# A change to a kernel

A Trainium2 kernel in raw Bass. Each change is traced through the code before it is run; then its result is given, and at the end why.

## The inputs

From the reference program:

~~~python
kernel_name = 'mk_dlrm_tower_d1_rec_r8_07d3df'
~~~

The reference program's inputs, by name, type and shape:

~~~text
dense_ctx: float32 [512, 16]
ids: int32 [512, 27]
tbl_0: float32 [1250, 128]
tbl_1: float32 [125000, 128]
tbl_2: float32 [1000, 128]
tbl_3: float32 [1000, 128]
tbl_4: float32 [12500, 128]
tbl_5: float32 [1250, 128]
tbl_6: float32 [1250, 128]
tbl_7: float32 [1250, 128]
tbl_8: float32 [12500, 128]
tbl_9: float32 [1250, 128]
tbl_10: float32 [1250, 128]
tbl_11: float32 [12500, 128]
tbl_12: float32 [1000, 128]
tbl_13: float32 [1250, 128]
tbl_14: float32 [12500, 128]
tbl_15: float32 [12500, 128]
tbl_16: float32 [1000, 128]
tbl_17: float32 [1000, 128]
tbl_18: float32 [12500, 128]
tbl_19: float32 [1000, 128]
tbl_20: float32 [12500, 128]
tbl_21: float32 [12500, 128]
tbl_22: float32 [1250, 128]
tbl_23: float32 [1250, 128]
tbl_24: float32 [1000, 128]
tbl_25: float32 [1000, 128]
tbl_26: float32 [1250, 128]
W_top1: float32 [367, 512]
b_top1: float32 [512]
W_top2: float32 [512, 256]
b_top2: float32 [256]
W_top3: float32 [256, 1]
~~~

## The kernel

This version passes the check below.

~~~python
import concourse.bass as bass
import concourse.mybir as mybir
from contextlib import ExitStack
F32 = mybir.dt.float32
F32R = mybir.dt.float32r
I32 = mybir.dt.int32
I16 = mybir.dt.int16
ALU = mybir.AluOpType
ACT = mybir.ActivationFunctionType
P = 128
BATCH, D, DENSE = 512, 128, 16
H1, H2 = 512, 256
ROWS = [1250, 125000, 1000, 1000, 12500, 1250, 1250, 1250, 12500, 1250, 1250, 12500, 1000, 1250,
        12500, 12500, 1000, 1000, 12500, 1000, 12500, 12500, 1250, 1250, 1000, 1000, 1250]
NF = len(ROWS)
BLOCKS = BATCH // P
TP = P
NS = 12
SMALL = ([f for f in range(NF) if ROWS[f] == 1000] + [f for f in range(NF) if ROWS[f] == 1250])[:NS]
BIG = [f for f in range(NF) if f not in SMALL]
ORDER = BIG + SMALL[-1:] + SMALL[:-1]
NB = len(BIG)
SLOT = [ORDER.index(f) for f in SMALL]
COLS = [slice(0, BATCH)] * (NS - 1) + [slice(2 * P, BATCH)]
WIDTH = [cols.stop - cols.start for cols in COLS]
CHUNKS = [-(-ROWS[f] // TP) for f in SMALL]
MAXCH = max(CHUNKS)
PIECES = [[(0, 2), (2, 4), (4, CHUNKS[t])] if t == 0 else [(0, CHUNKS[t])] for t in range(NS)]
PIECE0 = [sum(len(p) for p in PIECES[:t]) for t in range(NS)]
HI_OF = [[PIECE0[t] + 1 + [first <= ch < end for first, end in PIECES[t]].index(True) for ch in range(CHUNKS[t])]
         for t in range(NS)]
RUN = 4
RUNS = [[(r, min(r + RUN, b)) for a, b in PIECES[t] for r in range(a, b, RUN)] for t in range(NS)]
RUNS_DONE = [sum(len(runs) for runs in RUNS[:t + 1]) for t in range(NS)]
RUN_OF = [n for n, run in enumerate(run for t in range(NS) for run in RUNS[t]) for _ in range(*run)]
KINDS = sorted(set(CHUNKS))
DONE = [sum(CHUNKS[:t + 1]) for t in range(NS)]
BYACT = [1, 2] * (NS // 2)
ACT_HOTS = [sum(BYACT[:t]) for t in range(NS)]
DVE_HOTS = [sum(CHUNKS[:t]) - ACT_HOTS[t] for t in range(NS)]
LO = 2
LOS = [[(a, min(a + LO, CHUNKS[t])) for a in range(0, CHUNKS[t], LO)] for t in range(NS)]
LOS_DONE = [sum(len(los) for los in LOS[:t]) for t in range(NS)]
LOWAT = [[min(a + 1, CHUNKS[t] - BYACT[t] - 1) for a, _ in LOS[t]] for t in range(NS)]
RAWS, SPLITS, HOTS, EBANKS = 4, 3, 16, 3
GROUP = 4
GATHERED = [NB + 1] * 2 + [NB] * 2
GROUPS = [[list(range(q, min(q + GROUP, GATHERED[c]))) for q in range(0, GATHERED[c], GROUP)]
          for c in range(BLOCKS)]
NG = len(GROUPS[0])
BEFORE = {2: (0, 0), 4: (0, 1), 5: (0, 2), 7: (0, 3), 8: (1, 0), 9: (1, 1), 10: (1, 2)}
LAST = NS - 1
EMB_USES = ([use for t in range(LAST) for use in ([BEFORE[t]] if t in BEFORE else []) + [t]]
            + [(1, 3), (2, 0), LAST, (2, 1), "z0", (2, 2), "z1", (2, 3), (3, 0), "z2", (3, 1), (3, 2), (3, 3), "z3"])
DVE_COPIES = [(2, NG - 1), (3, NG - 1)]
USE = {what: n for n, what in enumerate(EMB_USES)}
BLOCK_USES = [USE[LAST - 1] + 1, USE[1, NG - 1] + 1] + [max(USE[c, NG - 1], USE[LAST]) + 1 for c in (2, 3)]
ND = NF - 1
FOLDS = ND // 2
NPAIR = FOLDS * NF
ZW = NPAIR + DENSE
KCH = [(k, min(P, ZW - k)) for k in range(0, ZW, P)]
LANES = 32
QUADS = P // LANES
GCOLS = LANES // 2 * ND
def pair_rows():
    rows = []
    for k in range(FOLDS):
        for p in range(NF):
            a, b = (p, k + 1) if p <= k else (NF - 1 - p, NF - 1 - k)
            i, j = sorted((ORDER[a], ORDER[b]))
            rows.append(j * (j - 1) // 2 + i)
    return rows + list(range(NPAIR, ZW))
def build(nc, ids, small_ids, small_tables, tables, dense, w1, b1, w2, b2, w3, out):
    ctx = ExitStack()
    with ctx:
        def sb(name, shape, dt=F32):
            return ctx.enter_context(nc.sbuf_tensor(name, shape, dt))
        def ps(name, shape):
            return ctx.enter_context(nc.psum_tensor(name, shape, F32))
        def sem(name):
            return ctx.enter_context(nc.semaphore(name))
        idx = sb("idx", [P, BLOCKS, NF], I32)
        sids = sb("sids", [TP, RAWS, BATCH], I16)
        raw = sb("raw", [TP, RAWS, MAXCH * D])
        hi = sb("hi", [TP, SPLITS, MAXCH * D], F32R)
        lo = sb("lo", [TP, SPLITS, MAXCH * D], F32R)
        hot = sb("hot", [TP, HOTS, BATCH], F32R)
        square = sb("square", [TP, 2, BATCH])
        negrow = sb("negrow", [TP, len(KINDS), MAXCH])
        rowid = sb("rowid", [TP, len(KINDS), MAXCH])
        ident = sb("ident", [P, P])
        upper = sb("upper", [P, FOLDS, NF])
        got = sb("got", [P, BLOCKS, NB + 1, D])
        et = sb("et", [P, BATCH, NF])
        dots = sb("dots", [P, ND, LANES])
        z = sb("z", [P, BLOCKS, ZW])
        zt = sb("zt", [P, len(KCH), P])
        h1t = sb("h1t", [P, H1 // P, P])
        h2t = sb("h2t", [P, H2 // P, P])
        y = sb("y", [1, P, BLOCKS])
        w1s = sb("w1s", [P, len(KCH), H1])
        w2s = sb("w2s", [P, H1 // P, H2])
        w3s = sb("w3s", [P, H2 // P])
        b1s = sb("b1s", [P, H1 // P])
        b2s = sb("b2s", [P, H2 // P])
        emb = [ps(f"emb{i}", [P, BATCH]) for i in range(EBANKS)]
        gram = ps("gram", [P, 2, 512])
        hid = [ps(f"hid{i}", [P, 2, 256]) for i in range(2)]
        tail = ps("tail", [P, 512])
        hid2 = [tail[:, 0:P], hid[0][:, 0, P:2 * P]]
        def group_views(c, g):
            slots = GROUPS[c][g]
            return (et[:, c * P:(c + 1) * P, slots[0]:slots[-1] + 1],
                    emb[USE[c, g] % EBANKS][:, 0:len(slots) * P].rearrange("p (q b) -> p b q", b=P))
        def uses_copied(engine, uses):
            by_dve = sum(what in DVE_COPIES for what in EMB_USES[:uses])
            zs = sum(isinstance(what, str) for what in EMB_USES[:uses])
            engine.wait_ge(emb_copied, uses - by_dve - zs)
            if by_dve:
                engine.wait_ge(emb_copied_dve, by_dve)
            if zs:
                engine.wait_ge(zt_copied, 2 * zs)
        def z_lines(c):
            return z[:, c, 0:NPAIR].rearrange("p (k i) -> p k i", i=NF)
        idx_in = sem("idx_in")
        table_in = [sem(f"table_in{n}") for n in range(sum(len(p) for p in PIECES))]
        sids_in = [sem(f"sids_in{t}") for t in range(NS)]
        dense_in = sem("dense_in")
        w1_in, w2_in, vec_in = sem("w1_in"), sem("w2_in"), sem("vec_in")
        filled, consts, rows_made = sem("filled"), sem("consts"), sem("rows_made")
        gram_cleared = sem("gram_cleared")
        hi_made, lo_made = sem("hi_made"), sem("lo_made")
        hot_made, act_hot_made, runs_used = sem("hot_made"), sem("act_hot_made"), sem("runs_used")
        squared, warmed = sem("squared"), sem("warmed")
        emb_full, emb_copied, emb_copied_dve = sem("emb_full"), sem("emb_copied"), sem("emb_copied_dve")
        gathered = [[sem(f"gathered{c}_{g}") for g in range(NG)] for c in range(BLOCKS)]
        gram_full, dots_made = sem("gram_full"), sem("dots_made")
        folded, z_made = sem("folded"), sem("z_made")
        zt_full, zt_copied = sem("zt_full"), sem("zt_copied")
        h1_full, h1_made = sem("h1_full"), sem("h1_made")
        h2_full, h2_made, h2_high_made = sem("h2_full"), sem("h2_made"), sem("h2_high_made")
        y_full, y_copied, y_out = sem("y_full"), sem("y_copied"), sem("y_out")
        block = ctx.enter_context(nc.Block())
        @block.sync
        def _(sp):
            sp.dma_start(idx[:, :, :], ids.rearrange("(p c) f -> p c f", c=BLOCKS)).then_inc(idx_in, 16)
            for t in range(NS):
                if t >= RAWS:
                    sp.wait_ge(runs_used, RUNS_DONE[t - RAWS])
                sp.dma_start(sids[:, t % RAWS, :], small_ids[t, :].partition_broadcast(TP)).then_inc(sids_in[t], 16)
                for n, (a, b) in enumerate(PIECES[t]):
                    sp.dma_start(raw[:, t % RAWS, a * D:b * D],
                                 small_tables[t][:, a * D:b * D]
                                 ).then_inc(table_in[PIECE0[t] + n], 16)
                if t == RAWS:
                    sp.dma_start(z[:, :, NPAIR:ZW], dense.rearrange("(p c) d -> p c d", c=BLOCKS)).then_inc(dense_in, 16)
                    sp.dma_start(w1s[:, :, :], w1.rearrange("(n p) m -> p n m", p=P)).then_inc(w1_in, 16)
                    sp.dma_start(w2s[:, :, :], w2.rearrange("(k p) m -> p k m", p=P)).then_inc(w2_in, 16)
                    sp.dma_start(w3s[:, :], w3).then_inc(vec_in, 16)
                    sp.dma_start(b1s[:, :], b1).then_inc(vec_in, 16)
                    sp.dma_start(b2s[:, :], b2).then_inc(vec_in, 16)
            sp.wait_ge(y_copied, BLOCKS)
            sp.dma_start(out.rearrange("b o -> o b"), y[:, :, :].rearrange("o p c -> o (p c)")).then_inc(y_out, 16)
            sp.wait_ge(y_out, 16)
        @block.gpsimd
        def _(pool):
            for n, ch in enumerate(KINDS):
                nc.gpsimd.iota(rowid[:, n, 0:ch], pattern=[[1, ch]], base=0, channel_multiplier=ch,
                               allow_small_or_imprecise_dtypes=True).then_inc(rows_made, 1)
                nc.gpsimd.iota(negrow[:, n, 0:ch], pattern=[[-1, ch]], base=0, channel_multiplier=-ch,
                               allow_small_or_imprecise_dtypes=True).then_inc(rows_made, 1)
            nc.gpsimd.memset(ident[:, :], 0.0).then_inc(filled, 1)
            nc.gpsimd.memset(upper[:, :, :], 0.0).then_inc(filled, 1)
            pool.wait_ge(filled, 2)
            nc.gpsimd.affine_select(out=ident[:, :], in_=ident[:, :], compare_op=ALU.not_equal, fill=1.0,
                                    base=0, pattern=[[-1, P]], channel_multiplier=1).then_inc(consts, 1)
            nc.gpsimd.affine_select(out=upper[:, :, :], in_=upper[:, :, :], compare_op=ALU.is_ge, fill=1.0,
                                    base=0, pattern=[[1, FOLDS], [-1, NF]], channel_multiplier=0).then_inc(consts, 1)
            pool.wait_ge(idx_in, 16)
            for c in range(BLOCKS):
                for g, slots in enumerate(GROUPS[c]):
                    for q in slots:
                        pool.indirect_dma_start(got[:, c, q, :], None, tables[ORDER[q]][:, :],
                                                bass.IndirectOffsetOnAxis(idx[:, c, ORDER[q]:ORDER[q] + 1], 0)
                                                ).then_inc(gathered[c][g], 16)
        @block.scalar
        def _(act):
            def split_high(t):
                if t >= SPLITS:
                    act.wait_ge(runs_used, RUNS_DONE[t - SPLITS])
                for n, (a, b) in enumerate(PIECES[t]):
                    act.wait_ge(table_in[PIECE0[t] + n], 16)
                    nc.scalar.activation(hi[:, t % SPLITS, a * D:b * D], raw[:, t % RAWS, a * D:b * D],
                                         ACT.Copy).then_inc(hi_made, 1)
            def copy_small(t):
                act.wait_ge(runs_used, RUNS_DONE[t])
                nc.scalar.activation(et[:, COLS[t], SLOT[t]], emb[USE[t] % EBANKS][:, 0:WIDTH[t]], ACT.Copy).then_inc(emb_copied, 1)
            def copy_group(c, g):
                act.wait_ge(emb_full, c * NG + g + 1)
                nc.scalar.activation(*group_views(c, g), ACT.Copy).then_inc(emb_copied, 1)
            def one_hots(t):
                act.wait_ge(sids_in[t], 16)
                for i in range(BYACT[t]):
                    ch, m = CHUNKS[t] - BYACT[t] + i, ACT_HOTS[t] + i
                    if m == 0:
                        act.wait_ge(warmed, 1)
                    if m >= 2:
                        act.wait_ge(act_hot_made, m - 1)
                    nc.scalar.activation(square[:, m % 2, 0:WIDTH[t]], sids[:, t % RAWS, COLS[t]], ACT.Square,
                                         bias=negrow[:, KINDS.index(CHUNKS[t]), ch:ch + 1]
                                         ).then_inc(squared, 1)
                for i in range(BYACT[t]):
                    n, m = DONE[t] - BYACT[t] + i, ACT_HOTS[t] + i
                    act.wait_ge(squared, m + 1)
                    if n >= HOTS:
                        act.wait_ge(runs_used, RUN_OF[n - HOTS] + 1)
                    nc.scalar.activation(hot[:, n % HOTS, 0:WIDTH[t]], square[:, m % 2, 0:WIDTH[t]], ACT.Relu,
                                         bias=1.0, scale=-1.0).then_inc(act_hot_made, 1)
            def fold_first(c):
                act.wait_ge(dots_made, 2 * c + 1)
                nc.scalar.activation(z_lines(c), dots[:, 0:FOLDS, 0:NF], ACT.Copy).then_inc(folded, 1)
            def relu_1(c, half):
                act.wait_ge(h1_full, 2 * c + half + 1)
                for i in range(2):
                    m = 2 * half + i
                    last = nc.scalar.activation(h1t[:, m, :], hid[half][:, i, 0:P], ACT.Relu,
                                                bias=b1s[:, m:m + 1])
                last.then_inc(h1_made, 1)
            def relu_2(c):
                act.wait_ge(h2_full, 2 * c + 1)
                nc.scalar.activation(h2t[:, 0, :], hid2[0], ACT.Relu, bias=b2s[:, 0:1]).then_inc(h2_made, 1)
            act.wait_ge(rows_made, 2 * len(KINDS))
            nc.scalar.activation(square[:, 0, 0:1], negrow[:, 0, 0:1], ACT.Square).then_inc(warmed, 1)
            split_high(0)
            one_hots(0)
            for t in range(LAST):
                split_high(t + 1)
                one_hots(t + 1)
                if t in BEFORE:
                    copy_group(*BEFORE[t])
                copy_small(t)
            act.wait_ge(vec_in, 48)
            copy_group(1, 3)
            copy_group(2, 0)
            fold_first(0)
            copy_small(LAST)
            copy_group(2, 1)
            relu_1(0, 0)
            relu_1(0, 1)
            fold_first(1)
            relu_2(0)
            copy_group(2, 2)
            relu_1(1, 0)
            relu_1(1, 1)
            relu_2(1)
            fold_first(2)
            copy_group(3, 0)
            copy_group(3, 1)
            relu_1(2, 0)
            copy_group(3, 2)
            relu_1(2, 1)
            relu_2(2)
            fold_first(3)
            relu_1(3, 0)
            relu_1(3, 1)
            relu_2(3)
        @block.vector
        def _(dve):
            nc.vector.memset(gram[:, :, :], 0.0).then_inc(gram_cleared, 1)
            dve.wait_ge(rows_made, 2 * len(KINDS))
            for t in range(NS):
                dve.wait_ge(sids_in[t], 16)
                for ch in range(CHUNKS[t] - BYACT[t]):
                    for n, (a, b) in enumerate(LOS[t]):
                        if ch == LOWAT[t][n]:
                            dve.wait_ge(hi_made, HI_OF[t][a])
                            nc.vector.tensor_tensor(
                                lo[:, t % SPLITS, a * D:b * D], raw[:, t % RAWS, a * D:b * D],
                                hi[:, t % SPLITS, a * D:b * D].bitcast(F32), ALU.subtract).then_inc(lo_made, 1)
                    n = DONE[t] - CHUNKS[t] + ch
                    if n >= HOTS:
                        dve.wait_ge(runs_used, RUN_OF[n - HOTS] + 1)
                    nc.vector.tensor_scalar(hot[:, n % HOTS, 0:WIDTH[t]], sids[:, t % RAWS, COLS[t]],
                                            rowid[:, KINDS.index(CHUNKS[t]), ch:ch + 1], None,
                                            ALU.is_equal).then_inc(hot_made, 1)
            def relu_2_high(c):
                dve.wait_ge(h2_full, 2 * c + 2)
                nc.vector.tensor_scalar(h2t[:, 1, :], hid2[1], b2s[:, 1:2], 0.0, ALU.add, ALU.max
                                        ).then_inc(h2_high_made, 1)
            def copy_last_group(c):
                dve.wait_ge(emb_full, (c + 1) * NG)
                nc.vector.tensor_copy(*group_views(c, NG - 1)).then_inc(emb_copied_dve, 1)
            def copy_y(c):
                dve.wait_ge(y_full, c + 1)
                nc.vector.tensor_copy(y[:, :, c], tail[0:1, H2:H2 + P]).then_inc(y_copied, 1)
            def make_z(c):
                dve.wait_ge(gram_full, c + 1)
                if c:
                    dve.wait_ge(z_made, c)
                    dve.wait_ge(folded, c)
                for a, b in ((0, FOLDS), (FOLDS, ND)):
                    nc.vector.transpose(
                        dots[:, a:b, :].rearrange("p j (h g) -> p j h g", h=2),
                        gram[:, :, 0:GCOLS].rearrange("p h (g j) -> p j h g", j=ND)[:, a:b]
                    ).then_inc(dots_made, 1)
                dve.wait_ge(dots_made, 2 * c + 2)
                dve.wait_ge(folded, c + 1)
                nc.vector.copy_predicated(z_lines(c), upper[:, :, :].bitcast(I32),
                                          dots[:, ND - 1:FOLDS - 1:-1, NF - 1::-1]).then_inc(z_made, 1)
            def copy_zt(c):
                dve.wait_ge(zt_full, c + 1)
                zbank = emb[USE[f"z{c}"] % EBANKS]
                full = len(KCH) - 1
                nc.vector.tensor_copy(zt[:, 0:full, :].rearrange("p n b -> p (n b)"),
                                      zbank[:, 0:full * P]).then_inc(zt_copied, 1)
                nc.vector.tensor_copy(zt[0:KCH[-1][1], full, :],
                                      zbank[0:KCH[-1][1], full * P:(full + 1) * P]).then_inc(zt_copied, 1)
            dve.wait_ge(consts, 2)
            dve.wait_ge(vec_in, 48)
            make_z(0)
            copy_zt(0)
            make_z(1)
            relu_2_high(0)
            copy_zt(1)
            copy_last_group(2)
            copy_y(0)
            relu_2_high(1)
            make_z(2)
            copy_y(1)
            copy_zt(2)
            copy_last_group(3)
            relu_2_high(2)
            make_z(3)
            copy_y(2)
            copy_zt(3)
            relu_2_high(3)
            copy_y(3)
        @block.tensor
        def _(pe):
            def look_up_run(t, run):
                a, b = RUNS[t][run]
                bank = emb[USE[t] % EBANKS][:, 0:WIDTH[t]]
                if run == 0 and USE[t] >= EBANKS:
                    uses_copied(pe, USE[t] - EBANKS + 1)
                pe.wait_ge(hi_made, HI_OF[t][a])
                for ch in range(a, b):
                    act_ch = ch - (CHUNKS[t] - BYACT[t])
                    if act_ch < 0:
                        pe.wait_ge(hot_made, DVE_HOTS[t] + ch + 1)
                    else:
                        pe.wait_ge(act_hot_made, ACT_HOTS[t] + act_ch + 1)
                    nc.tensor.matmul(bank, hi[:, t % SPLITS, ch * D:(ch + 1) * D],
                                     hot[:, (DONE[t] - CHUNKS[t] + ch) % HOTS, 0:WIDTH[t]],
                                     start=(ch == 0), stop=False)
                pe.wait_ge(lo_made, LOS_DONE[t] + -(-b // LO))
                for ch in range(a, b):
                    last = nc.tensor.matmul(bank, lo[:, t % SPLITS, ch * D:(ch + 1) * D],
                                            hot[:, (DONE[t] - CHUNKS[t] + ch) % HOTS, 0:WIDTH[t]],
                                            start=False, stop=(ch == CHUNKS[t] - 1))
                last.then_inc(runs_used, 1)
            def transpose_group(c, g):
                n = USE[c, g]
                pe.wait_ge(gathered[c][g], 16 * len(GROUPS[c][g]))
                if n >= EBANKS:
                    uses_copied(pe, n - EBANKS + 1)
                for i, q in enumerate(GROUPS[c][g]):
                    last = nc.tensor.transpose(emb[n % EBANKS][:, i * P:(i + 1) * P], got[:, c, q, :],
                                               ident[:, :])
                last.then_inc(emb_full, 1)
            def some_dots(c, quarter):
                if quarter == 0:
                    uses_copied(pe, BLOCK_USES[c])
                    if c:
                        pe.wait_ge(dots_made, 2 * c)
                for g in range(quarter * LANES // 4, (quarter + 1) * LANES // 4):
                    for s in range(QUADS):
                        b = c * P + s * LANES + g
                        last = nc.tensor.matmul(
                            gram[s * LANES:s * LANES + ND, g // 16, g % 16 * ND:(g % 16 + 1) * ND],
                            et[:, b, 0:ND], et[:, b, 1:NF], start=True, stop=True)
                if quarter == 3:
                    last.then_inc(gram_full, 1)
            def transpose_z(c):
                if c == 0:
                    pe.wait_ge(dense_in, 16)
                pe.wait_ge(z_made, c + 1)
                n = USE[f"z{c}"]
                zbank = emb[n % EBANKS]
                uses_copied(pe, n - EBANKS + 1)
                for n, (k, rows) in enumerate(KCH):
                    last = nc.tensor.transpose(zbank[0:rows, n * P:(n + 1) * P], z[:, c, k:k + rows],
                                               ident[:, :])
                last.then_inc(zt_full, 1)
            def layer_1(c, half):
                if c:
                    pe.wait_ge(h1_made, 2 * (c - 1) + half + 1)
                    if half == 0:
                        pe.wait_ge(h2_high_made, c)
                for i in range(2):
                    m = 2 * half + i
                    for n, (k, rows) in enumerate(KCH):
                        if m == 0 and n != 1:
                            pe.wait_ge(zt_copied, 2 * c + (n > 0) + 1)
                        last = nc.tensor.matmul(hid[half][:, i, 0:P], w1s[0:rows, n, m * P:(m + 1) * P],
                                                zt[0:rows, n, :], start=(n == 0), stop=(n == len(KCH) - 1))
                last.then_inc(h1_full, 1)
            def layer_2(c, half):
                if c and half == 0:
                    pe.wait_ge(y_copied, c)
                pe.wait_ge(h1_made, 2 * c + half + 1)
                for m in range(H2 // P):
                    for k in range(2 * half, 2 * half + 2):
                        last = nc.tensor.matmul(hid2[m], w2s[:, k, m * P:(m + 1) * P], h1t[:, k, :],
                                                start=(k == 0), stop=(k == H1 // P - 1))
                    if half == 1:
                        last.then_inc(h2_full, 1)
            def layer_3(c):
                for k in range(H2 // P):
                    pe.wait_ge((h2_made, h2_high_made)[k], c + 1)
                    last = nc.tensor.matmul(tail[0:1, H2:H2 + P], w3s[:, k:k + 1], h2t[:, k, :],
                                            start=(k == 0), stop=(k == H2 // P - 1))
                last.then_inc(y_full, 1)
            pe.wait_ge(consts, 2)
            for t in range(LAST):
                if t in BEFORE:
                    transpose_group(*BEFORE[t])
                for run in range(len(RUNS[t])):
                    look_up_run(t, run)
            pe.wait_ge(gram_cleared, 1)
            look_up_run(LAST, 0)
            some_dots(0, 0)
            look_up_run(LAST, 1)
            some_dots(0, 1)
            transpose_group(1, 3)
            some_dots(0, 2)
            transpose_group(2, 0)
            some_dots(0, 3)
            look_up_run(LAST, 2)
            transpose_group(2, 1)
            pe.wait_ge(w1_in, 16)
            pe.wait_ge(w2_in, 16)
            pe.wait_ge(vec_in, 48)
            some_dots(1, 0)
            transpose_z(0)
            some_dots(1, 1)
            layer_1(0, 0)
            some_dots(1, 2)
            layer_1(0, 1)
            some_dots(1, 3)
            layer_2(0, 0)
            layer_2(0, 1)
            transpose_group(2, 2)
            transpose_z(1)
            transpose_group(2, 3)
            layer_1(1, 0)
            layer_3(0)
            some_dots(2, 0)
            layer_1(1, 1)
            some_dots(2, 1)
            layer_2(1, 0)
            some_dots(2, 2)
            layer_2(1, 1)
            some_dots(2, 3)
            layer_3(1)
            transpose_group(3, 0)
            transpose_z(2)
            transpose_group(3, 1)
            layer_1(2, 0)
            transpose_group(3, 2)
            layer_1(2, 1)
            transpose_group(3, 3)
            layer_2(2, 0)
            some_dots(3, 0)
            some_dots(3, 1)
            layer_2(2, 1)
            some_dots(3, 2)
            some_dots(3, 3)
            layer_3(2)
            transpose_z(3)
            layer_1(3, 0)
            layer_1(3, 1)
            layer_2(3, 0)
            layer_2(3, 1)
            layer_3(3)
def kernel(**inputs):
    import numpy as np
    import concourse.bacc as bacc
    from concourse.bass_utils import run_bass_kernel_spmd
    def padded(a, rows):
        out = np.zeros((rows,) + a.shape[1:], a.dtype)
        out[:len(a)] = a
        return out
    given = {name: np.asarray(a) for name, a in inputs.items()}
    ids = given["ids"]
    arrays = {
        "ids": ids,
        "small_ids": ids.reshape(P, BLOCKS, NF).transpose(2, 1, 0).reshape(NF, BATCH)[SMALL].astype(np.int16),
        "dense": given["dense_ctx"],
        "w1": padded(given["W_top1"][pair_rows()], len(KCH) * P),
        "b1": given["b_top1"].reshape(H1 // P, P).T,
        "w2": given["W_top2"],
        "b2": given["b_top2"].reshape(H2 // P, P).T,
        "w3": given["W_top3"].reshape(H2 // P, P).T,
    }
    for f in ORDER[:GATHERED[0]]:
        arrays[f"tbl_{f}"] = given[f"tbl_{f}"]
    for t, f in enumerate(SMALL):
        arrays[f"small_{t}"] = padded(given[f"tbl_{f}"], CHUNKS[t] * TP).reshape(TP, CHUNKS[t] * D)
    arrays = {f"in_{k}": np.ascontiguousarray(a) for k, a in arrays.items()}
    nc = bacc.Bacc("TRN2", target_bir_lowering=False, num_devices=1)
    aps = {name[3:]: nc.dram_tensor(name, a.shape, mybir.dt.from_np(a.dtype), kind="ExternalInput").ap()
           for name, a in arrays.items()}
    out = nc.dram_tensor("out_y", (BATCH, 1), F32, kind="ExternalOutput").ap()
    tables = {f: aps.pop(f"tbl_{f}") for f in ORDER[:GATHERED[0]]}
    small_tables = [aps.pop(f"small_{t}") for t in range(NS)]
    build(nc, tables=tables, small_tables=small_tables, out=out, **aps)
    return run_bass_kernel_spmd(nc, [arrays], core_ids=[0]).results[0]["out_y"]
~~~

## The check

Each version is built for the chip and then run in the instruction-level simulator with its race detector on. The run must end, and the outputs must be finite and agree with the reference within bounds. A version can fail by a data race, a semaphore race, a deadlock, NaN or inf, wrong values, a read of memory that it has not written, or a refusal by the build. The simulator fills memory that was never written with NaN and refuses most reads of bytes that still belong to an earlier tile.

## Change 1, to the kernel above

~~~diff
--- before.py
+++ after.py
@@ -21,7 +21,7 @@
 ORDER = BIG + SMALL[-1:] + SMALL[:-1]
 NB = len(BIG)
 SLOT = [ORDER.index(f) for f in SMALL]
-COLS = [slice(0, BATCH)] * (NS - 1) + [slice(2 * P, BATCH)]
+COLS = [slice(0, BATCH)] * (NS - 1) + [slice(P, BATCH)]
 WIDTH = [cols.stop - cols.start for cols in COLS]
 CHUNKS = [-(-ROWS[f] // TP) for f in SMALL]
 MAXCH = max(CHUNKS)
@@ -44,17 +44,18 @@
 LOWAT = [[min(a + 1, CHUNKS[t] - BYACT[t] - 1) for a, _ in LOS[t]] for t in range(NS)]
 RAWS, SPLITS, HOTS, EBANKS = 4, 3, 16, 3
 GROUP = 4
-GATHERED = [NB + 1] * 2 + [NB] * 2
+GATHERED = [NB + 1] + [NB] * 3
 GROUPS = [[list(range(q, min(q + GROUP, GATHERED[c]))) for q in range(0, GATHERED[c], GROUP)]
           for c in range(BLOCKS)]
 NG = len(GROUPS[0])
 BEFORE = {2: (0, 0), 4: (0, 1), 5: (0, 2), 7: (0, 3), 8: (1, 0), 9: (1, 1), 10: (1, 2)}
 LAST = NS - 1
 EMB_USES = ([use for t in range(LAST) for use in ([BEFORE[t]] if t in BEFORE else []) + [t]]
-            + [(1, 3), (2, 0), LAST, (2, 1), "z0", (2, 2), "z1", (2, 3), (3, 0), "z2", (3, 1), (3, 2), (3, 3), "z3"])
+            + [(1, 3), (2, 0), (2, 1), "z0", (2, 2), "z1", (2, 3), (3, 0), (3, 1), "z2", (3, 2), (3, 3), "z3"])
 DVE_COPIES = [(2, NG - 1), (3, NG - 1)]
 USE = {what: n for n, what in enumerate(EMB_USES)}
-BLOCK_USES = [USE[LAST - 1] + 1, USE[1, NG - 1] + 1] + [max(USE[c, NG - 1], USE[LAST]) + 1 for c in (2, 3)]
+BLOCK_USES = [USE[LAST - 1] + 1] + [USE[c, NG - 1] + 1 for c in range(1, BLOCKS)]
+PAIRED = 10
 ND = NF - 1
 FOLDS = ND // 2
 NPAIR = FOLDS * NF
@@ -113,6 +114,11 @@
             slots = GROUPS[c][g]
             return (et[:, c * P:(c + 1) * P, slots[0]:slots[-1] + 1],
                     emb[USE[c, g] % EBANKS][:, 0:len(slots) * P].rearrange("p (q b) -> p b q", b=P))
+        def zt_views(c, n):
+            rows = KCH[n][1]
+            return zt[0:rows, n, :], emb[USE[f"z{c}"] % EBANKS][0:rows, n * P:(n + 1) * P]
+        def look_up_bank(t):
+            return hid[1][:, :, :].rearrange("p i m -> p (i m)")[:, 0:WIDTH[t]] if t == LAST else emb[USE[t] % EBANKS][:, :]
         def uses_copied(engine, uses):
             by_dve = sum(what in DVE_COPIES for what in EMB_USES[:uses])
             zs = sum(isinstance(what, str) for what in EMB_USES[:uses])
@@ -121,6 +127,7 @@
                 engine.wait_ge(emb_copied_dve, by_dve)
             if zs:
                 engine.wait_ge(zt_copied, 2 * zs)
+                engine.wait_ge(zt_mid_copied, zs)
         def z_lines(c):
             return z[:, c, 0:NPAIR].rearrange("p (k i) -> p k i", i=NF)
         idx_in = sem("idx_in")
@@ -134,10 +141,11 @@
         hot_made, act_hot_made, runs_used = sem("hot_made"), sem("act_hot_made"), sem("runs_used")
         squared, warmed = sem("squared"), sem("warmed")
         emb_full, emb_copied, emb_copied_dve = sem("emb_full"), sem("emb_copied"), sem("emb_copied_dve")
+        last_copied = sem("last_copied")
         gathered = [[sem(f"gathered{c}_{g}") for g in range(NG)] for c in range(BLOCKS)]
         gram_full, dots_made = sem("gram_full"), sem("dots_made")
         folded, z_made = sem("folded"), sem("z_made")
-        zt_full, zt_copied = sem("zt_full"), sem("zt_copied")
+        zt_full, zt_copied, zt_mid_copied = sem("zt_full"), sem("zt_copied"), sem("zt_mid_copied")
         h1_full, h1_made = sem("h1_full"), sem("h1_made")
         h2_full, h2_made, h2_high_made = sem("h2_full"), sem("h2_made"), sem("h2_high_made")
         y_full, y_copied, y_out = sem("y_full"), sem("y_copied"), sem("y_out")
@@ -195,7 +203,8 @@
                                          ACT.Copy).then_inc(hi_made, 1)
             def copy_small(t):
                 act.wait_ge(runs_used, RUNS_DONE[t])
-                nc.scalar.activation(et[:, COLS[t], SLOT[t]], emb[USE[t] % EBANKS][:, 0:WIDTH[t]], ACT.Copy).then_inc(emb_copied, 1)
+                nc.scalar.activation(et[:, COLS[t], SLOT[t]], look_up_bank(t), ACT.Copy
+                                     ).then_inc(last_copied if t == LAST else emb_copied, 1)
             def copy_group(c, g):
                 act.wait_ge(emb_full, c * NG + g + 1)
                 nc.scalar.activation(*group_views(c, g), ACT.Copy).then_inc(emb_copied, 1)
@@ -220,6 +229,10 @@
             def fold_first(c):
                 act.wait_ge(dots_made, 2 * c + 1)
                 nc.scalar.activation(z_lines(c), dots[:, 0:FOLDS, 0:NF], ACT.Copy).then_inc(folded, 1)
+            def copy_zt_ends(c):
+                for n in (0, 2):
+                    act.wait_ge(zt_full, len(KCH) * c + n + 1)
+                    nc.scalar.activation(*zt_views(c, n), ACT.Copy).then_inc(zt_copied, 1)
             def relu_1(c, half):
                 act.wait_ge(h1_full, 2 * c + half + 1)
                 for i in range(2):
@@ -243,25 +256,29 @@
             act.wait_ge(vec_in, 48)
             copy_group(1, 3)
             copy_group(2, 0)
+            copy_small(LAST)
             fold_first(0)
-            copy_small(LAST)
             copy_group(2, 1)
+            copy_zt_ends(0)
             relu_1(0, 0)
             relu_1(0, 1)
             fold_first(1)
             relu_2(0)
             copy_group(2, 2)
+            copy_zt_ends(1)
             relu_1(1, 0)
             relu_1(1, 1)
+            fold_first(2)
             relu_2(1)
-            fold_first(2)
             copy_group(3, 0)
+            copy_zt_ends(2)
             copy_group(3, 1)
             relu_1(2, 0)
             copy_group(3, 2)
             relu_1(2, 1)
+            fold_first(3)
             relu_2(2)
-            fold_first(3)
+            copy_zt_ends(3)
             relu_1(3, 0)
             relu_1(3, 1)
             relu_2(3)
@@ -308,40 +325,35 @@
                 dve.wait_ge(folded, c + 1)
                 nc.vector.copy_predicated(z_lines(c), upper[:, :, :].bitcast(I32),
                                           dots[:, ND - 1:FOLDS - 1:-1, NF - 1::-1]).then_inc(z_made, 1)
-            def copy_zt(c):
-                dve.wait_ge(zt_full, c + 1)
-                zbank = emb[USE[f"z{c}"] % EBANKS]
-                full = len(KCH) - 1
-                nc.vector.tensor_copy(zt[:, 0:full, :].rearrange("p n b -> p (n b)"),
-                                      zbank[:, 0:full * P]).then_inc(zt_copied, 1)
-                nc.vector.tensor_copy(zt[0:KCH[-1][1], full, :],
-                                      zbank[0:KCH[-1][1], full * P:(full + 1) * P]).then_inc(zt_copied, 1)
+            def copy_zt_middle(c):
+                dve.wait_ge(zt_full, len(KCH) * c + 2)
+                nc.vector.tensor_copy(*zt_views(c, 1)).then_inc(zt_mid_copied, 1)
             dve.wait_ge(consts, 2)
             dve.wait_ge(vec_in, 48)
             make_z(0)
-            copy_zt(0)
+            copy_zt_middle(0)
             make_z(1)
             relu_2_high(0)
-            copy_zt(1)
+            copy_zt_middle(1)
             copy_last_group(2)
             copy_y(0)
+            make_z(2)
             relu_2_high(1)
-            make_z(2)
+            copy_zt_middle(2)
             copy_y(1)
-            copy_zt(2)
             copy_last_group(3)
+            make_z(3)
             relu_2_high(2)
-            make_z(3)
+            copy_zt_middle(3)
             copy_y(2)
-            copy_zt(3)
             relu_2_high(3)
             copy_y(3)
         @block.tensor
         def _(pe):
             def look_up_run(t, run):
                 a, b = RUNS[t][run]
-                bank = emb[USE[t] % EBANKS][:, 0:WIDTH[t]]
-                if run == 0 and USE[t] >= EBANKS:
+                bank = look_up_bank(t)
+                if run == 0 and t < LAST and USE[t] >= EBANKS:
                     uses_copied(pe, USE[t] - EBANKS + 1)
                 pe.wait_ge(hi_made, HI_OF[t][a])
                 for ch in range(a, b):
@@ -368,13 +380,33 @@
                     last = nc.tensor.transpose(emb[n % EBANKS][:, i * P:(i + 1) * P], got[:, c, q, :],
                                                ident[:, :])
                 last.then_inc(emb_full, 1)
-            def some_dots(c, quarter):
-                if quarter == 0:
-                    uses_copied(pe, BLOCK_USES[c])
-                    if c:
-                        pe.wait_ge(dots_made, 2 * c)
+            def enter_block(c):
+                uses_copied(pe, BLOCK_USES[c])
+                if c == 1:
+                    pe.wait_ge(last_copied, 1)
+                if c:
+                    pe.wait_ge(dots_made, 2 * c)
+            def paired_dots(c):
+                enter_block(c)
+                flat = et[:, :, :].rearrange("p b f -> p (b f)")
+                apart = (LANES + 1) * NF
+                for g in range(0, PAIRED, 2):
+                    for s in range(0, QUADS, 2):
+                        first = (c * P + s * LANES + g) * NF
+                        def both(slot, width):
+                            end = first + slot + width + apart
+                            return flat[:, end - 2 * apart:end].rearrange("p (n f) -> p n f", f=apart
+                                                                          )[:, :, apart - width:apart]
+                        nc.tensor.matmul(
+                            gram[s * LANES:(s + 2) * LANES, g // 16, g % 16 * ND:(g % 16 + 2) * ND],
+                            both(0, LANES), both(1, ND), start=True, stop=True)
+            def some_dots(c, quarter, paired=()):
+                if quarter == 0 and not paired:
+                    enter_block(c)
                 for g in range(quarter * LANES // 4, (quarter + 1) * LANES // 4):
                     for s in range(QUADS):
+                        if g in paired and g % 2 == s % 2:
+                            continue
                         b = c * P + s * LANES + g
                         last = nc.tensor.matmul(
                             gram[s * LANES:s * LANES + ND, g // 16, g % 16 * ND:(g % 16 + 1) * ND],
@@ -389,22 +421,24 @@
                 zbank = emb[n % EBANKS]
                 uses_copied(pe, n - EBANKS + 1)
                 for n, (k, rows) in enumerate(KCH):
-                    last = nc.tensor.transpose(zbank[0:rows, n * P:(n + 1) * P], z[:, c, k:k + rows],
-                                               ident[:, :])
-                last.then_inc(zt_full, 1)
-            def layer_1(c, half):
-                if c:
+                    nc.tensor.transpose(zbank[0:rows, n * P:(n + 1) * P], z[:, c, k:k + rows],
+                                        ident[:, :]).then_inc(zt_full, 1)
+            def layer_1_part(c, m):
+                half, i = divmod(m, 2)
+                if c and i == 0:
                     pe.wait_ge(h1_made, 2 * (c - 1) + half + 1)
                     if half == 0:
                         pe.wait_ge(h2_high_made, c)
-                for i in range(2):
-                    m = 2 * half + i
-                    for n, (k, rows) in enumerate(KCH):
-                        if m == 0 and n != 1:
-                            pe.wait_ge(zt_copied, 2 * c + (n > 0) + 1)
-                        last = nc.tensor.matmul(hid[half][:, i, 0:P], w1s[0:rows, n, m * P:(m + 1) * P],
-                                                zt[0:rows, n, :], start=(n == 0), stop=(n == len(KCH) - 1))
-                last.then_inc(h1_full, 1)
+                for n, (k, rows) in enumerate(KCH):
+                    if m == 0:
+                        pe.wait_ge(*((zt_copied, 2 * c + 1), (zt_mid_copied, c + 1), (zt_copied, 2 * c + 2))[n])
+                    last = nc.tensor.matmul(hid[half][:, i, 0:P], w1s[0:rows, n, m * P:(m + 1) * P],
+                                            zt[0:rows, n, :], start=(n == 0), stop=(n == len(KCH) - 1))
+                if i == 1:
+                    last.then_inc(h1_full, 1)
+            def layer_1(c, half):
+                layer_1_part(c, 2 * half)
+                layer_1_part(c, 2 * half + 1)
             def layer_2(c, half):
                 if c and half == 0:
                     pe.wait_ge(y_copied, c)
@@ -435,8 +469,8 @@
             transpose_group(1, 3)
             some_dots(0, 2)
             transpose_group(2, 0)
+            look_up_run(LAST, 2)
             some_dots(0, 3)
-            look_up_run(LAST, 2)
             transpose_group(2, 1)
             pe.wait_ge(w1_in, 16)
             pe.wait_ge(w2_in, 16)
@@ -452,32 +486,33 @@
             layer_2(0, 1)
             transpose_group(2, 2)
             transpose_z(1)
+            layer_3(0)
             transpose_group(2, 3)
             layer_1(1, 0)
-            layer_3(0)
             some_dots(2, 0)
-            layer_1(1, 1)
+            layer_1_part(1, 2)
             some_dots(2, 1)
+            layer_1_part(1, 3)
+            some_dots(2, 2)
             layer_2(1, 0)
-            some_dots(2, 2)
+            some_dots(2, 3)
             layer_2(1, 1)
-            some_dots(2, 3)
+            transpose_group(3, 0)
+            transpose_group(3, 1)
+            transpose_z(2)
             layer_3(1)
-            transpose_group(3, 0)
-            transpose_z(2)
-            transpose_group(3, 1)
+            transpose_group(3, 2)
             layer_1(2, 0)
-            transpose_group(3, 2)
+            pe.addr_align(256, max_nops=0)
+            transpose_group(3, 3)
             layer_1(2, 1)
-            transpose_group(3, 3)
+            paired_dots(3)
+            for quarter in range(4):
+                some_dots(3, quarter, range(PAIRED))
             layer_2(2, 0)
-            some_dots(3, 0)
-            some_dots(3, 1)
             layer_2(2, 1)
-            some_dots(3, 2)
-            some_dots(3, 3)
+            transpose_z(3)
             layer_3(2)
-            transpose_z(3)
             layer_1(3, 0)
             layer_1(3, 1)
             layer_2(3, 0)
~~~

### Trace

1. Hunks in order.
- `COLS`: `WIDTH[11]` goes 256 → 384.
- `GATHERED` = [16,15,15,15]. `EMB_USES` loses `LAST`, and z2 comes after (3,1). `BLOCK_USES` is rebuilt and `PAIRED` = 10.
- `zt_views` and `look_up_bank` are new; the LAST look-up moves to `hid[1]`.
- `uses_copied` also waits on `zt_mid_copied`. Semaphores `last_copied` and `zt_mid_copied` are new.
- Scalar: `copy_small` uses the new bank, `copy_zt_ends` is new, and calls are reordered.
- Vector: `copy_zt` becomes `copy_zt_middle`, and calls are reordered.
- Tensor: `enter_block`, `paired_dots`, a skip in `some_dots`, `zt_full` per transpose, `layer_1_part`, calls reordered, `addr_align`.

2. Slots. `SMALL` takes the eight 1000-row tables and four of 1250, so NB = 15, and `SLOT[11]` = 15. Block 0 gathers q = 0..15, so slot 15 of columns 0..127 comes from group (0,3). Blocks 1–3 get slot 15 from `et[:, COLS[t], SLOT[t]]`, columns 128..511. Every byte has one writer. Group (1,3) now has 3 gathers, and its wait is `16 * len(GROUPS[c][g])` = 48. Closed.

3. Use numbers: (1,2)=16, t10=17, (1,3)=18, (2,0)=19, (2,1)=20, z0=21, (2,2)=22, z1=23, (2,3)=24, (3,0)=25, (3,1)=26, z2=27, (3,2)=28, (3,3)=29, z3=30. `BLOCK_USES` = [18,19,25,30]. ACT increments `emb_copied` in use order: 21 through (2,1), then (2,2)=22, (3,0)=23, (3,1)=24, (3,2)=25. For (3,3), `uses_copied(27)` asks 27-1-2 = 24, meaning (3,1) is copied, plus zt 4/2; its bank 2 was last used by 26. For z3, `uses_copied(28)` asks emb 24, zt 6, mid 3; bank 0 was last used by z2. Block 3 asks 25, dve 2, zt 6, mid 3. Counts agree.

4. Does LAST in `hid[1]` collide with layer 1? The bank is first written by `look_up_run(LAST, 0)`, all 384 columns with start=True. Between its runs PE writes only gram and emb banks, so the accumulation bits survive. `layer_1(0, 1)` follows `some_dots(1, 0)`, whose `enter_block(1)` has `pe.wait_ge(last_copied, 1)`. That wait also guards block 1's read of slot 15, and blocks 2 and 3 come later. `hid2[1]` is in `hid[0]`. Closed.

5. `paired_dots(3)`. `apart` = 33*27 = 891. For s=0, g=0: first = 384*27 = 10368. `both(0,32)`: end = 11291, range 9509..11291, split into two rows of 891, keeping the last 32 of each: 10368..10399 and 11259..11290. The second start is first+891, sample b+33, that is (s+1, g+1). `both(1,26)` gives first+1..first+26 and the same at +891. Last trip s=2, g=8: b=456 with partner 489; the 5 extra elements belong to sample 490, in block 3 and written. The end is within 13824.

6. Output: 64 partitions from 0 or 64, 52 columns, at most column 260 of bank 0. Rows 0..31 × first 26 columns are (s,g); rows 32..63 × second 26 are (s+1,g+1). The cross blocks are wrong at (even s, odd g) and (odd s, even g). `some_dots` skips only `g % 2 == s % 2`, so those cross blocks are rewritten on rows 0..25 by later PE matmuls; the Trainium skill (TensorE page) says matmuls complete in program order. Each uses start=True, so it overwrites. M = 64 and N = 52 are within limits; both views have two free dimensions with element steps along one partition.

7. Do rows 26..31, no longer zero, reach z? The direct fold reads lane 26, but `upper` is 1 wherever i > k, and k is at most 12, so i = 26 is always replaced. The reversed copy reads lane 26 only at i = 0, where k - 0 >= 0 leaves the mask 0. Row 26 is finite and unused. Closed.

8. zt hand-off. PE increments `zt_full` 3 per block; ACT waits 3c+1 and 3c+3, DVE 3c+2. `layer_1_part` at m=0 waits `zt_copied` 2c+1, mid c+1, `zt_copied` 2c+2, matching chunks 0, 1, 2. Overwriting zt while layer 1 of c-1 reads it is barred because transpose_z(c) follows all of layer_1(c-1) on PE. The byte ranges are ordered.

9. Bank level: ACT reads `zbank` columns 0..127 after the first transpose while PE may still write columns 128..383 of the same bank, and DVE and ACT may read it together. The Trainium skill (PSUM page) states that two engines on one bank × quadrant collide on hardware, reads included. Nothing orders these at bank level. The bytes are disjoint, however, and every same-byte pair is ordered. Whether the simulator counts disjoint columns of one bank is not shown by the printed code. The earlier code put `hid2` in two banks and kept its bank uses apart, so this is a real open risk.

10. Deadlock. PE prefix: LAST runs, dots(0,*), (2,1), dots(1,0). ACT has (1,3), (2,0), LAST, fold(0), and each producer precedes. `layer_3(0)` needs relu_2(0) and relu_2_high(0), after make_z(1) with gram_full 2, already issued. dots(2,0) needs dve copy 1: copy_last_group(2) follows mid(1), and both producers are earlier. transpose_z(2) needs z_made 3, from gram_full 3 and fold_first(2), placed after relu_1(1,1), whose layer_1_part(1,3) is earlier. ACT's copy_zt_ends(2) precedes copy (3,1), while PE transposes (3,1) then z2 and needs only emb 22 there. paired_dots(3) needs (3,2), after relu_1(2,0), and copy_last_group(3), after copy_y(1), fed by layer_3(1). z3 needs fold_first(3), which precedes relu_2(2). No cycle.

11. Reuse of h and tail. layer_1(c) follows layer_2(c-1) on PE, covering h1t. layer_3(c-1) precedes layer_2(c), covering h2t; `pe.wait_ge(y_copied, c)` covers tail. Layer 1 part 0 waits `h2_high_made` c, covering `hid2[1]`. dots is guarded by z_made and folded c. Two more semaphores are small. `addr_align(256, max_nops=0)` touches no data; its definition is not printed.

12. Forecast: indices, counts and orders close. The riskiest new access is the early ACT read of `zbank` (step 9); at byte level it is closed by `act.wait_ge(zt_full, len(KCH) * c + n + 1)`, with a bank-conflict report as the main alternative. A pass is more likely.

Verdict before the run: it passes the check (chance of passing: 66 in 100).

### Result

The version was refused by the build.

~~~text
AssertionError: matmul: the stationary operand (lhsT) lowers to [[13824, 128], [891, 2], [1, 32]], which must be a [K, M] pattern with exactly one free dimension (got 3 dims including the partition dim); slice or rearrange lhsT so its free dims merge (the compiler back end: "RHS AP can only have one free dimension")
  line 552, in kernel: build(nc, tables=tables, small_tables=small_tables, out=out, **aps)
  line 351, in build: @block.tensor
  line 509, in _: paired_dots(3)
  line 400, in paired_dots: nc.tensor.matmul(
~~~

## Trying a fix

The message says that a stationary operand must be a [K, M] pattern with exactly one free dimension. `paired_dots(3)` passes `both(0, LANES)`. Its `apart` is (LANES + 1) * NF = 33 * 27 = 891, so it takes two runs of 32 elements that lie 891 apart: the printed [891, 2], [1, 32] behind the partition pair [13824, 128]. Those runs cannot merge. The added `both(0, LANES), both(1, ND)` line set it off, and step 6 wrongly accepts both views. The repair here is to put the two samples' features into one run of 64 columns for block 3. Copying them into a small zeroed SBUF buffer keeps the pairing, whereas padding `et` would need about 10 KiB more per partition. The moving view may keep two dimensions; its output gets the same shape. No other matmul has such an lhsT.

~~~diff
--- before.py
+++ after.py
@@ -96,4 +96,5 @@
         et = sb("et", [P, BATCH, NF])
         dots = sb("dots", [P, ND, LANES])
+        pairs = sb("pairs", [P, QUADS // 2 * (PAIRED // 2), 2 * LANES])
         z = sb("z", [P, BLOCKS, ZW])
         zt = sb("zt", [P, len(KCH), P])
@@ -143,4 +144,5 @@
         emb_full, emb_copied, emb_copied_dve = sem("emb_full"), sem("emb_copied"), sem("emb_copied_dve")
         last_copied = sem("last_copied")
+        pairs_made = sem("pairs_made")
         gathered = [[sem(f"gathered{c}_{g}") for g in range(NG)] for c in range(BLOCKS)]
         gram_full, dots_made = sem("gram_full"), sem("dots_made")
@@ -286,4 +288,5 @@
         def _(dve):
             nc.vector.memset(gram[:, :, :], 0.0).then_inc(gram_cleared, 1)
+            nc.vector.memset(pairs[:, :, :], 0.0).then_inc(pairs_made, 1)
             dve.wait_ge(rows_made, 2 * len(KINDS))
             for t in range(NS):
@@ -343,4 +346,13 @@
             copy_y(1)
             copy_last_group(3)
+            uses_copied(dve, BLOCK_USES[3])
+            dve.wait_ge(last_copied, 1)
+            dve.wait_ge(pairs_made, 1)
+            for n in range(2):
+                nc.vector.tensor_copy(
+                    pairs[:, :, n * LANES:n * LANES + ND].rearrange("p (s g) f -> p s g f", s=QUADS // 2),
+                    et[:, 3 * P:4 * P, 0:ND].rearrange("p (s g) f -> p s g f", g=LANES
+                                                       )[:, n:QUADS:2, n:PAIRED + n:2, :]
+                ).then_inc(pairs_made, 1)
             make_z(3)
             relu_2_high(2)
@@ -389,4 +401,5 @@
             def paired_dots(c):
                 enter_block(c)
+                pe.wait_ge(pairs_made, 3)
                 flat = et[:, :, :].rearrange("p b f -> p (b f)")
                 apart = (LANES + 1) * NF
@@ -399,6 +412,7 @@
                                                                           )[:, :, apart - width:apart]
                         nc.tensor.matmul(
-                            gram[s * LANES:(s + 2) * LANES, g // 16, g % 16 * ND:(g % 16 + 2) * ND],
-                            both(0, LANES), both(1, ND), start=True, stop=True)
+                            gram[s * LANES:(s + 2) * LANES, g // 16, g % 16 * ND:(g % 16 + 2) * ND
+                                 ].rearrange("p (n f) -> p n f", f=ND),
+                            pairs[:, s // 2 * (PAIRED // 2) + g // 2, :], both(1, ND), start=True, stop=True)
             def some_dots(c, quarter, paired=()):
                 if quarter == 0 and not paired:
~~~

The stationary operand becomes one run of 64 written columns. The Vector engine fills it after all writers of block 3, and TensorE waits for the memset and both copies. Every producer those waits need is issued earlier, so no cycle appears. The buffer adds 2560 bytes per partition, about 211420 in all against about 212800. Remaining risks are the two-dimensional moving view, the strided copy views, and shared bank access in the zt hand-off. Chance of passing: 72 in 100.

The patched version failed with a data race.

~~~text
PsumBankConflict: PSUM bank conflict (core 0): Activation READ(emb0) and the earlier PE WRITE(emb0) both use PSUM bank 0, partitions 0-31, and nothing orders them: the earlier instruction is PE instruction #410 and engine Activation is only synchronized with PE instructions through #408. Two engines may not access one 2048-byte PSUM bank within the same 32-partition quadrant at the same time, reads included and whether or not their bytes overlap (here partitions 0-110 on PE and 0-127 on Activation): the bank is one single-ported RAM per partition and the hardware does not arbitrate. On trn2 the NEFF runs to completion and NRT reports TRAINIUM_NC_ERROR_TYPE_PSUM_COLLISION (NRT_EXEC_COMPLETED_WITH_ERR, code 1004), a colliding read can return corrupted data and a colliding Activation or DVE write is mostly dropped; measured for every pairing of a PE write, an Activation read or write and a DVE read or write in one block, clean across quadrants and across banks. Order the two with a semaphore wait, or put them on different banks. (neuron-cc's scheduler fences such pairs, in a pass concou
~~~

### A second try, on top of the first

The first fault is gone, since the version now builds. Another that it hid shows: a conflict on `emb0` between an Activation read and the earlier PE write #410, with only #408 awaited. `transpose_z` issues three transposes into one bank, each raising `zt_full`. `copy_zt_ends` reads after the first, at `len(KCH) * c + 1`, so the third, with KCH[2]'s 111 rows (partitions 0-110), is likely #410. Step 9 named this risk. `copy_zt_middle` also reads that bank after the second transpose, unordered against PE and Activation. All eight banks are taken, so here order is to come from waits. Activation waits for all three transposes, and Vector additionally waits for both end copies of that block. This keeps the split of the copies over two engines and covers every block.

~~~diff
--- before.py
+++ after.py
@@ -233,6 +233,6 @@
                 nc.scalar.activation(z_lines(c), dots[:, 0:FOLDS, 0:NF], ACT.Copy).then_inc(folded, 1)
             def copy_zt_ends(c):
+                act.wait_ge(zt_full, len(KCH) * (c + 1))
                 for n in (0, 2):
-                    act.wait_ge(zt_full, len(KCH) * c + n + 1)
                     nc.scalar.activation(*zt_views(c, n), ACT.Copy).then_inc(zt_copied, 1)
             def relu_1(c, half):
@@ -330,5 +330,6 @@
                                           dots[:, ND - 1:FOLDS - 1:-1, NF - 1::-1]).then_inc(z_made, 1)
             def copy_zt_middle(c):
-                dve.wait_ge(zt_full, len(KCH) * c + 2)
+                dve.wait_ge(zt_full, len(KCH) * (c + 1))
+                dve.wait_ge(zt_copied, 2 * c + 2)
                 nc.vector.tensor_copy(*zt_views(c, 1)).then_inc(zt_mid_copied, 1)
             dve.wait_ge(consts, 2)
~~~

TensorE, Activation and Vector now use each z bank in turn, and the bank's next writer already waits for both copy counts. Each `copy_zt_ends(c)` needs only Vector work placed before `copy_zt_middle(c)`, so no cycle forms. The `hid`, `tail` and `gram` uses stay ordered by their own waits. The remaining risk is in the paired matmuls and their buffer copies, which the stopped run may not have reached. Chance of passing: 80 in 100.

The patched version passed the check.

The last run passes, so the paired matmuls in block 3 with their buffer and the new bank waits go through the simulator together; no hunk was run alone, and the patched version was not run on a chip. It cures both faults. It gives up copying z columns during later transposes and beside the other engine. "wrongly accepts both views" goes too far: the moving view kept two free dimensions and passed. Padding `et` to 32 elements a sample, which the first try weighs by its size, would not have merged the two runs by itself: the samples would still lie 33 samples apart. The Vector wait on `zt_full` is implied by `zt_copied`.

## Why change 1 failed

For the stationary operand of a plain matmul like this one, only one free dimension may be left once those that can merge have merged; the rule comes from the build's message. Before the change, every stationary operand was one run, such as `et[:, b, 0:ND]`.

The second fault falls under the rule that two engines on one PSUM bank and quadrant must be ordered, whatever their bytes; the run's message and the Trainium skill (PSUM page) both give it. Before the change, `zt_full` rose once per block, after the last transpose, and `copy_zt` on Vector alone read the bank.

The trace in hindsight. Step 6 had the first deciding fact in its last sentence and passed over it: "both views have two free dimensions with element steps along one partition." It did not check the stationary operand on its own. The same sentence's "M = 64 and N = 52 are within limits" tests sizes and not pattern shape. The address ranges worked out in step 5 are right.

Step 9 found the second fault, `zbank` read by Scalar while Tensor still writes that bank, but left it as an open risk, and step 12 let byte-level order outweigh it. The second run reported it once a program could be built. The slot and semaphore counts of steps 2, 3 and 8 recount correctly; counts that order bytes do not by themselves order a bank.

To carry over. When a change packs two samples into one matmul by a strided view, write out the stationary operand's pattern and check that its free dimensions merge into one, apart from the checks of size and addresses. When it splits the reading of a PSUM bank over engines or starts it early, check the order by bank and quadrant, not by bytes.
